# A change to a kernel

A Trainium2 kernel in raw Bass. Each change is traced through the code before it is run; then its result is given, and at the end why.

## The inputs

The reference program's inputs, by name, type and shape:

~~~text
L0_attn_embeddings: float32 [8, 256, 128]
L0_attn_Wq: float32 [16, 128, 8]
L0_attn_bq: float32 [16, 8]
L0_attn_Wk: float32 [16, 128, 8]
L0_attn_bk: float32 [16, 8]
L0_attn_Wv: float32 [16, 128, 8]
L0_attn_bv: float32 [16, 8]
L0_attn_Wo: float32 [128, 128]
L0_attn_bo: float32 [128]
L0_ffn_Wr: float32 [8, 128]
L0_ffn_br: float32 [8]
L0_ffn_W1: float32 [8, 512, 128]
L0_ffn_b1: float32 [8, 512]
L0_ffn_W2: float32 [8, 128, 512]
L0_ffn_b2: float32 [8, 128]
L0_ffn_gamma: float32 [128]
L0_ffn_beta: float32 [128]
L1_attn_miu_x: float32 [1, 1, 128]
L1_attn_lambda_: float32 [5, 1, 1, 128]
L1_attn_A_lora: float32 [128, 160]
L1_attn_B_lora: float32 [5, 32, 128]
L1_attn_td_miu: float32 [1, 1, 128]
L1_attn_td_A: float32 [128, 64]
L1_attn_td_B: float32 [64, 128]
L1_attn_u: float32 [2, 64]
L1_attn_Wr: float32 [128, 128]
L1_attn_Wk: float32 [128, 128]
L1_attn_Wv: float32 [128, 128]
L1_attn_Wg: float32 [128, 128]
L1_attn_Wo: float32 [128, 128]
L1_attn_gn_gamma: float32 [128]
L1_attn_gn_beta: float32 [128]
L1_ffn_theta: float32 [128, 128]
L1_ffn_phi: float32 [128, 128]
L1_ffn_theta_noise: float32 [128, 128]
L1_ffn_phi_noise: float32 [128, 128]
L2_attn_ln_gamma: float32 [128]
L2_attn_ln_beta: float32 [128]
L2_attn_w_qkv: float32 [128, 384]
L2_attn_b_qkv: float32 [384]
L2_attn_w_out: float32 [128, 128]
L2_attn_b_out: float32 [128]
L2_ffn_Wqkv: float32 [6, 128, 3072]
L2_ffn_q_scale: float32 [6, 64]
L2_ffn_k_scale: float32 [6, 64]
L2_ffn_Wo: float32 [6, 1024, 128]
L2_ffn_ln_g: float32 [6, 128]
L2_ffn_ln_b: float32 [6, 128]
L2_ffn_W1: float32 [6, 128, 682]
L2_ffn_b1: float32 [6, 682]
L2_ffn_W2: float32 [6, 341, 128]
L2_ffn_b2: float32 [6, 128]
L3_attn_Wqkv: float32 [128, 384]
L3_attn_Wout: float32 [128, 128]
L3_attn_bout: float32 [128]
L3_ffn_gate_kernel: float32 [128, 8]
L3_ffn_w0_kernel: float32 [8, 128, 256]
L3_ffn_w1_kernel: float32 [8, 128, 256]
L3_ffn_wo_kernel: float32 [8, 256, 128]
~~~

## The kernel

This version passes the check below. Parts that the changes do not touch are left out, as marked.

~~~python
from contextlib import ExitStack
import numpy as np
import concourse.bass as bass
from concourse import mybir
ALU = mybir.AluOpType
ACT = mybir.ActivationFunctionType
AX = mybir.AxisListType
F32 = mybir.dt.float32
BF16 = mybir.dt.bfloat16
U32 = mybir.dt.uint32
P = 128
D = 128
B, SEQ = 8, 256
TILES = B * SEQ // P
HALVES = SEQ // P
HEADS, DK = 16, 8
# ... lines 17 to 19 left out
class Signals:
# ... lines 21 to 23 left out
        self.per = per
# ... lines 25 to 27 left out
    def __call__(self, name, step, k=0):
        return self.sems[name], step * self.per[name] + (self.base[name] + k)
    def use(self, per):
        assert set(per) <= set(self.sems)
        self.per = per
# ... lines 33 to 45 left out
        self.eng, self.signals, self.name, self.step, self.n = eng, signals, name, step, 0
# ... lines 47 to 66 left out
NORM_SIGNALS = dict(norm_chain=1, moments=1, var=1, rstd=1, xn=1, xT_psum=1, xT=1)
class Norm:
    def __init__(self, chip, ctx, tiles, turned=True):
        self.tiles = tiles
        sb = lambda name, shape: ctx.enter_context(chip.nc.sbuf_tensor(chip.tag + "norm_" + name, shape, F32))
# ... lines 72 to 80 left out
def norm_vector(nc, dve, sig, m, step, source, target, used, which="", settled=()):
    T = m.tiles
# ... lines 83 to 100 left out
def norm_rstd(nc, pool, sig, chip, m, step, which=""):
    pool.wait_ge(*sig("var" + which, step, 1))
    nc.gpsimd.tensor_tensor(m.rstd[:, :], m.var[:, :], chip.minus_half[:, :].to_broadcast([P, m.tiles]), ALU.pow)\
# ... lines 104 to 119 left out
TWO_PI_2 = float(np.float32(np.round((TWO_PI - TWO_PI_1) * 2 ** 20) / 2 ** 20))
# ... lines 121 to 126 left out
        sb = lambda name, shape: ctx.enter_context(nc.sbuf_tensor("angle_" + name, shape, F32))
        parts, angle, turns = sb("parts", [P, 4, D]), sb("sum", [P, 2, D]), sb("turns", [P, 2, D])
        sig = chip.once
        sig.use(dict(loaded=64, chain=10, reduced=1, set=2, entered=16 * (L1_GROUPS + 1)))
# ... lines 131 to 170 left out
def stage_l1_ffn(chip, cossin):
    nc, sig = chip.nc, chip.loop
    sig.use(L1_FFN_SIGNALS)
    T = TILES // L1_GROUPS
    with ExitStack() as ctx:
        sb = lambda name, shape: ctx.enter_context(nc.sbuf_tensor(chip.tag + name, shape, F32))
# ... lines 177 to 246 left out
        def _(pool):
            for step in range(L1_GROUPS):
                pool.wait_ge(*sig("var", step, 1))
                nc.gpsimd.tensor_tensor(norm.rstd[:, of(step)], norm.var[:, of(step)], chip.minus_half[:, :].to_broadcast([P, T]), ALU.pow)\
# ... lines 251 to 274 left out
EXPERTS = 8
TOKEN_TILES = 4
LOADS = 4
def moe_signals(gated, chunks):
    per = dict(NORM_SIGNALS, logits=1, routed=1, top=1, gap=1, exp_gap=1, h_psum=EXPERTS * chunks,
               hidden=EXPERTS * chunks, o_psum=EXPERTS, mixed=EXPERTS, x=1 if gated else 2, route_chain=10)
    if gated:
        per.update(silu=EXPERTS * chunks)
    else:
        per.update(rwT_psum=1, rwT=1, bias_psum=1, based=1, moments2=1, var2=1, rstd2=1, out_chain=3)
    return per
def stage_moe(chip, level):
    nc, T = chip.nc, TOKEN_TILES
    sig, loaded = chip.loop, chip.once
# ... lines 289 to 296 left out
    with ExitStack() as ctx:
        sb = lambda name, shape, dt=F32: ctx.enter_context(nc.sbuf_tensor(chip.tag + name, shape, dt))
        ps = lambda name, shape: ctx.enter_context(nc.psum_tensor(chip.tag + name, shape, F32))
# ... lines 300 to 306 left out
        if not gated:
            b_gate, b_up, b_down = sb("b_gate", [P, EXPERTS]), sb("b_up", [P, EXPERTS, chunks]), sb("b_down", [EXPERTS, D])
            gamma, beta = sb("gamma", [P, D]), sb("beta", [P, D])
# ... lines 310 to 330 left out
        def _(sp):
            names = [("w_gate", w_gate), ("iota", iota)]
            if not gated:
                names += [("b_gate", b_gate), ("b_up", b_up), ("b_down", b_down), ("gamma", gamma), ("beta", beta)]
# ... lines 335 to 458 left out
        def _(pool):
            def deviation(step):
                pool.wait_ge(*sig("var", step, 1))
                nc.gpsimd.tensor_tensor(norm.rstd[:, of(step)], norm.var[:, of(step)], chip.minus_half[:, :].to_broadcast([P, T]), ALU.pow)\
                  .then_inc(sig["rstd"], 1)
            def second_deviation(step):
                pool.wait_ge(*sig("var2", step, 1))
                nc.gpsimd.tensor_tensor(rstd2[:, :], var2[:, :], chip.minus_half[:, :].to_broadcast([P, T]), ALU.pow)\
# ... lines 467 to 473 left out
        def _(dve):
            def statistics(step):
                first = of(step).start
                for t in range(T):
                    ins = nc.vector.bn_stats(norm.stats[:, first + t, :], x_of(step)[:, t, :])
                ins.then_inc(sig["norm_chain"], 1)
                sig.apart(dve, "norm_chain", step, 1)
                for t in range(T):
                    ins = nc.vector.bn_aggr(norm.moments[:, first + t, :], norm.stats[:, first + t, :])
# ... lines 483 to 485 left out
            def normalize(step):
# ... lines 487 to 491 left out
                first = of(step).start
                for t in range(T):
                    ins = nc.vector.tensor_scalar(xn[:, step % 2, t, :], x_of(step)[:, t, :], norm.moments[:, first + t, 0:1],
                                                  norm.rstd[:, first + t:first + t + 1], ALU.subtract, ALU.mult)
                ins.then_inc(sig["xn"], 1)
            def choose(step):
# ... lines 498 to 501 left out
                else:
                    ins = nc.vector.tensor_tensor(logits[:, :, :], lg, b_gate[:, :].rearrange("p (a e) -> p a e", a=1).to_broadcast([P, T, EXPERTS]), ALU.add)
# ... lines 504 to 514 left out
            def route(step, chain):
# ... lines 516 to 523 left out
                ids = iota[:, :].rearrange("p (a e) -> p a e", a=1).to_broadcast(every)
                chain(nc.vector.tensor_tensor(to, ids, indexf[:, :, 0:1].to_broadcast(every), ALU.is_equal))
                chain(nc.vector.tensor_tensor(pick[:, :, :], ids, indexf[:, :, 1:2].to_broadcast(every), ALU.is_equal))
                chain(nc.vector.tensor_tensor(to, to, weights[:, :, 0:1].to_broadcast(every), ALU.mult))
                chain(nc.vector.tensor_tensor(pick[:, :, :], pick[:, :, :], weights[:, :, 1:2].to_broadcast(every), ALU.mult))
# ... lines 529 to 569 left out
            def finish_mix(step, out):
# ... lines 571 to 575 left out
                out(nc.vector.tensor_tensor(mix, mix, gamma[:, :].rearrange("p (a d) -> p a d", a=1).to_broadcast(row), ALU.mult))
                nc.vector.tensor_tensor(mix, mix, beta[:, :].rearrange("p (a d) -> p a d", a=1).to_broadcast(row), ALU.add).then_inc(sig["x"], 1)
# ... lines 578 to 631 left out
def joined(a, prefix, parts):
    columns = []
    for name, width in parts:
        v = a.pop(prefix + name) if prefix + name in a else a[name]
        v = np.asarray(v, np.float32).reshape(v.shape[0], width)
        columns.append(np.concatenate([v, np.zeros((P - v.shape[0], width), np.float32)]))
    return np.concatenate(columns, axis=1)
GROUPS, BAND = 4, 32
PAIRS = HEADS // 2
ROOM = 3
# ... lines 642 to 653 stand in the diff
        per.update(heads=2, negmax=GROUPS, negmaxT=1, q_aug=2)
    if level == 2:
        per.update(norm_chain_a=1, moments_a=1, var_a=1, rstd_a=1, xn_a=1, residual=1)
    return per
def stage_attention(chip, level):
    nc, sig, once = chip.nc, chip.loop, chip.once
    causal, softmax = level != 2, level != 3
    cut = causal and softmax
    scale = float(DK) ** -0.5
    dram = chip.dram
    T = HALVES
# ... lines 665 to 670 stand in the diff
        pack = sb("pack", [P, sum(width for _, width in ATTN_PARTS[level])])
# ... lines 672 to 679 stand in the diff
        if level == 2:
            chip.tag, tag = chip.tag + "second_", chip.tag
            second_norm = Norm(chip, ctx, 2 * T, turned=False)
            chip.tag = tag
            x1 = sb("x1", [P, T, D])
        xn, xT = sb("xn", [P, T, D]), sb("xT", [P, SEQ])
        if softmax:
            q_heads, k_heads, q_aug = (sb(name, [P, ROOM, GROUPS, SEQ]) for name in ("q_heads", "k_heads", "q_aug"))
        else:
            flat, k_heads, turned = sb("flat", [P, ROOM, 4, SEQ]), sb("k_heads", [P, ROOM, 2, GROUPS, SEQ]), sb("turned", [P, 2, 2, SEQ])
        v = sb("v", [P, ROOM, T, HEADS, BAND])
# ... lines 691 to 696 stand in the diff
        duo = ps("duo", [P, 2, T * SEQ])
        pvT = ps("pvT", [P, 2, SEQ])
        turn = ps("turn", [P, 4 * P])
        tokens2 = lambda bank: bank[:, 0:SEQ].rearrange("p (t d) -> p t d", t=T)
        kinds2 = lambda bank: bank.rearrange("p (n s) -> p n s", n=2)
        runs = lambda step: 0 <= step < B
# ... lines 703 to 706 left out
        def _(sp):
            sp.dma_start(pack[:, :], dram[f"A{level}_pack"]).then_inc(once["loaded"], 16)
            sp.dma_start(masks[:, :], dram["masks"]).then_inc(once["loaded"], 16)
        @block.tensor
        def _(pe):
            def turn_free(*before):
                for name, step, count in before:
                    if runs(step) and name in sig.per:
                        pe.wait_ge(*sig(name, step, count))
                        return
            def duo_free(*before):
                for name, step, count in before:
                    if runs(step) and name in sig.per:
# ... lines 720 to 726 left out
            def project(step):
# ... lines 728 to 730 left out
                for n, w in enumerate([wq, wk] if softmax else [wq, wk, tiles["wq_swap"], tiles["wk_swap"]]):
                    ins = nc.tensor.matmul(duo[:, n // 2, (n % 2) * SEQ:(n % 2 + 1) * SEQ], w[:, :], xT[:, :], start=True, stop=True)
# ... lines 733 to 740 left out
            def first_score(step, g):
                if softmax and g % 2 == 0:
# ... lines 743 to 746 left out
                if cut:
                    for j in range(GROUPS):
                        nc.tensor.matmul(kinds2(quad[:, j, :])[:, :, 0:P], ident_bf[:, :],
                                         mask[:, :].rearrange("p (o s) -> p o s", o=1).to_broadcast([P, T, P]),
                                         start=True, stop=False, skip_group_check=True)
                for t in range(T):
                    for j in range(GROUPS):
                        band = slice(BAND * j, BAND * (j + 1))
                        if softmax:
                            query, key = q_heads[band, step % ROOM, g, :], k_heads[band, step % ROOM, g, :]
                        else:
                            query, key = flat[band, step % ROOM, 0, :], k_heads[band, step % ROOM, 0, g, :]
                        if cut:
                            ins = nc.tensor.matmul(quad[:, j, t * P:(2 * t + 1) * P], query[:, t * P:(t + 1) * P],
                                                   key[:, 0:(t + 1) * P], start=False, stop=True, skip_group_check=True)
                        else:
                            ins = nc.tensor.matmul(quad[:, j, t * SEQ:(t + 1) * SEQ], query[:, t * P:(t + 1) * P], key,
                                                   start=True, stop=True, skip_group_check=True)
# ... lines 765 to 770 left out
                    ins = nc.tensor.transpose(turn[:, t * P:(t + 1) * P], negmax[:, t, :], chip.ident[:, :])
                ins.then_inc(sig["negmaxT"], 1)
            def score(step, n):
                if softmax and n % 4 == 0:
                    pe.wait_ge(*sig("q_aug", step, n // 4 + 1))
# ... lines 776 to 786 stand in the diff
                        if softmax:
                            query, key = q_aug[band, step % ROOM, g, :], k_heads[band, step % ROOM, g, :]
                        else:
# ... lines 790 to 796 stand in the diff
                    pe.wait_ge(*once("set", 1))
                if g == 0:
                    pe.wait_ge(*sig("v", step, 1))
# ... lines 800 to 806 stand in the diff
                        ins = nc.tensor.matmul(pvT[BAND * j:BAND * (j + 1), g % 2, first:SEQ], v[:, step % ROOM, t, GROUPS * g + j, :],
                                               probs[:, GROUPS * g + j, t * SEQ:(t + 1) * SEQ - first], start=t == 0, stop=t == T - 1,
                                               skip_group_check=True)
                ins.then_inc(sig["pvT"], 1)
# ... lines 811 to 828 left out
            def body(s):
# ... lines 830 to 834 left out
                if runs(s - 1):
                    duo_free(("probs", s - 1, 1))
# ... lines 837 to 842 left out
                if runs(s - 1):
                    duo_free(("probs", s - 1, 2))
# ... lines 845 to 848 left out
                if runs(s - 1):
                    duo_free(("probs", s - 1, 3))
                    score(s - 1, 3)
                if runs(s + 1):
                    duo_free(("probs", s - 1, 4), ("probs", s - 1, 3), ("probs", s - 1, 2), ("probs", s - 1, 1), ("probs", s - 2, 8), ("probs", s - 2, 7), ("probs", s - 2, 6), ("probs", s - 2, 5), ("rope", s, 1), ("heads", s, 2), ("probs", s - 2, 4), ("probs", s - 2, 3), ("probs", s - 2, 2), ("probs", s - 2, 1), ("probs", s - 3, 8), ("probs", s - 3, 7), ("probs", s - 3, 6), ("probs", s - 3, 5))
# ... lines 854 to 864 left out
                if runs(s - 1):
                    duo_free(("rope", s + 1, 1), ("heads", s + 1, 2), ("probs", s - 1, 4))
# ... lines 867 to 869 left out
                if runs(s - 1):
                    duo_free(("probs", s - 1, 5))
# ... lines 872 to 877 left out
                if runs(s - 1):
                    duo_free(("probs", s - 1, 6))
                    score(s - 1, 6)
                if softmax and runs(s):
# ... lines 882 to 885 left out
                if runs(s - 1):
                    duo_free(("probs", s - 1, 7))
# ... lines 888 to 890 left out
                if runs(s):
                    duo_free(("probs", s - 1, 8), ("probs", s - 1, 7), ("probs", s - 1, 6), ("probs", s - 1, 5), ("rope", s + 1, 1), ("heads", s + 1, 2))
# ... lines 893 to 896 left out
        def _(act):
            def copy_xT(step):
# ... lines 899 to 903 left out
                if level == 2:
                    ins = nc.scalar.activation(xT[:, :], turn[:, 0:SEQ], ACT.Identity, bias=tiles["beta"][:, 0:1],
                                               scale=tiles["gamma"][:, 0:1])
# ... lines 907 to 909 left out
            def read_projection(step, half):
# ... lines 911 to 914 left out
                if softmax:
                    for g in (2 * half, 2 * half + 1):
                        for n, (to, bias) in enumerate(((q_heads, tiles["bq"]), (k_heads, tiles["bk"]))):
                            ins = nc.scalar.activation(to[:, step % ROOM, g, :], duo[:, 0, n * SEQ:(n + 1) * SEQ], ACT.Identity,
                                                       bias=bias[:, g:g + 1], scale=heads_of[:, g:g + 1])
                    ins.then_inc(sig["heads"], 1)
                else:
                    nc.scalar.activation(flat[:, step % ROOM, 0:2, :], kinds2(duo[:, 0, :]), ACT.Copy).then_inc(sig["flat"], 1)
# ... lines 923 to 928 left out
            def exponential(step, n):
# ... lines 930 to 932 left out
                to = probs[:, 2 * n:2 * n + 2, :]
                nc.scalar.activation(to, duo[:, :, 0:T * SEQ - (P if causal else 0)], ACT.Exp, scale=scale).then_inc(sig["probs"], 1)
# ... lines 935 to 943 left out
            def body(s):
# ... lines 945 to 948 left out
                if not softmax and runs(s):
# ... lines 950 to 958 left out
                if not softmax and runs(s):
# ... lines 960 to 966 left out
                if softmax and runs(s + 1):
                    read_projection(s + 1, 1)
                if not softmax and runs(s):
# ... lines 970 to 976 left out
                if not softmax and runs(s):
# ... lines 978 to 983 left out
        def _(pool):
            def power(m, step, which):
                pool.wait_ge(*sig("var" + which, step, 1))
                nc.gpsimd.tensor_tensor(m.rstd[:, of(step)], m.var[:, of(step)], chip.minus_half[:, :].to_broadcast([P, T]), ALU.pow)\
# ... lines 988 to 992 left out
            def add_bias(step):
                if step == 0:
                    pool.wait_ge(*once("loaded", 1))
                pool.wait_ge(*sig("xn", step, 1))
                xs = x_of(step)
                if level == 2:
                    nc.gpsimd.tensor_tensor(xs, xs, x1[:, :, :], ALU.add).then_inc(sig["residual"], 1)
# ... lines 1000 to 1005 stand in the diff
                    pool.wait_ge(*(sig("scores", step - ROOM + 1) if kind else sig("first_scores", step - ROOM + 1)))
                keys = flat[:, step % ROOM, 2 * kind + 1:2 * kind + 2, :].to_broadcast([P, GROUPS, SEQ])
                of_group = heads_of[:, :].rearrange("p (g o) -> p g o", o=1).to_broadcast([P, GROUPS, SEQ])
                nc.gpsimd.tensor_tensor(k_heads[:, step % ROOM, kind], keys, of_group, ALU.mult).then_inc(sig["k_heads"], 1)
            if softmax:
                nc.gpsimd.memset(negmax[:, :, :], 0.0).then_inc(once["set"], 1)
            nc.gpsimd.memset(v[:, :, :, :, :], 0.0).then_inc(once["set"], 1)
            if softmax:
                pool.wait_ge(*once("set", 0, 2))
                nc.gpsimd.memset(v[:, :, :, :, DK:DK + 1], 1.0).then_inc(once["set"], 1)
# ... lines 1016 to 1030 stand in the diff
            def statistics(m, source, step, which):
                if step > 1:
                    dve.wait_ge(*sig("rstd" + which, step - 1))
                first = of(step).start
                for t in range(T):
                    ins = nc.vector.bn_stats(m.stats[:, first + t, :], source[:, t, :])
                ins.then_inc(sig["norm_chain" + which], 1)
                sig.apart(dve, "norm_chain" + which, step, 1)
                for t in range(T):
                    ins = nc.vector.bn_aggr(m.moments[:, first + t, :], m.stats[:, first + t, :])
# ... lines 1041 to 1043 left out
            def normalize(m, source, target, step, which):
                dve.wait_ge(*sig("rstd" + which, step, 1))
                first = of(step).start
                for t in range(T):
                    ins = nc.vector.tensor_scalar(target[:, t, :], source[:, t, :], m.moments[:, first + t, 0:1],
                                                  m.rstd[:, first + t:first + t + 1], ALU.subtract, ALU.mult)
# ... lines 1050 to 1065 left out
            def copy_v(step):
# ... lines 1067 to 1072 left out
                vh = turn[:, 0:SEQ].rearrange("p (t h c) -> p t h c", t=T, c=DK)
                if softmax:
                    bias = tiles["bv"][:, :].rearrange("p (o h c) -> p o h c", o=1, c=DK).to_broadcast([P, T, HEADS, DK])
                    ins = nc.vector.tensor_tensor(v[:, step % ROOM, :, :, 0:DK], vh, bias, ALU.add)
                else:
                    ins = nc.vector.tensor_copy(v[:, step % ROOM, :, :, 0:DK], vh)
                ins.then_inc(sig["v"], 1)
            def rotate(step):
                if step == 0:
                    dve.wait_ge(*once("loaded", 1))
                cos, sin = (tiles["rope"][:, n:n + 1, :].to_broadcast([P, 2, SEQ]) for n in range(2))
                dve.wait_ge(*sig("proj", step, 1))
                dve.wait_ge(*sig("rope", step))
                nc.vector.tensor_tensor(turned[:, 1], kinds2(duo[:, 1, :]), sin, ALU.mult).then_inc(sig["rope_chain"], 1)
                dve.wait_ge(*sig("flat", step, 1))
                nc.vector.tensor_tensor(turned[:, 0], kinds2(duo[:, 0, :]), cos, ALU.mult).then_inc(sig["rope_chain"], 1)
                dve.wait_ge(*sig("rope_chain", step, 2))
                nc.vector.tensor_tensor(flat[:, step % ROOM, 2:4, :], turned[:, 0], turned[:, 1], ALU.add).then_inc(sig["rope"], 1)
            def reduce(step, g):
                if softmax:
# ... lines 1093 to 1097 left out
                    if causal:
# ... lines 1099 to 1119 left out
            def divide(step, half):
# ... lines 1121 to 1123 left out
                if softmax:
# ... lines 1125 to 1131 left out
                for t in range(T):
                    ins = nc.vector.tensor_tensor(context[:, t, 2 * half:2 * half + 2, :, :], weighed[:, 2 * t:2 * t + 2, :, 0:DK],
                                                  to[:, 2 * t:2 * t + 2].to_broadcast([P, 2, GROUPS, DK]), ALU.mult)
# ... lines 1135 to 1138 left out
                xs = x_of(step)
                nc.vector.tensor_tensor(xs, tokens2(turn), xs, ALU.add).then_inc(sig["x"], 1)
            def body(s):
                if runs(s + 3):
                    first_statistics(s + 3)
                if runs(s - 1):
                    reduce(s - 1, 3)
                if level == 2 and runs(s + 1):
                    second_normalize(s + 1)
                if runs(s - 3):
                    add_output(s - 3)
                if softmax and runs(s - 1):
                    add_negmax(s - 1, 0)
                if softmax and runs(s - 1):
                    add_negmax(s - 1, 1)
                if runs(s):
                    reduce(s, 0)
                if runs(s - 2):
                    divide(s - 2, 0)
                if runs(s + 2):
                    first_normalize(s + 2)
                if runs(s):
                    reduce(s, 1)
                if runs(s - 2):
                    divide(s - 2, 1)
                if level == 2 and runs(s + 2):
                    second_statistics(s + 2)
                if runs(s + 1):
                    copy_v(s + 1)
                if not softmax and runs(s + 1):
                    rotate(s + 1)
                if runs(s):
                    reduce(s, 2)
            for s in range(-3, B + 3):
                body(s)
            dve.wait_ge(*sig("x", B - 1, 1))
    sig.ended(B)
    once.ended(1)
RW_HEADS, HS = 2, 64
LORA_R, TD_R = 32, 64
MIXES = 5
LANES = P // LORA_R
KEYS = 32
INNER_LEVELS, OUTER_LEVELS = 6, 3
# ... lines 1183 to 1189 left out
RW_PARTS = [("miu_x", 1), ("lambda", MIXES), ("td_miu", 1), ("u", 1), ("gamma", 1), ("beta", 1), ("A", MIXES * LORA_R),
            ("B4", LANES * D), ("B5", D), ("td_A", TD_R), ("td_B", D), ("wr", D), ("wk", D), ("wv", D), ("wg", D), ("wo", D),
            ("level_masks", INNER_LEVELS * KEYS)]
def stage_rwkv(chip):
    nc, dram, sig, once = chip.nc, chip.dram, chip.loop, chip.once
    sig.use(RW_SIGNALS)
    once.use(dict(loaded=16, set=1))
    T = HALVES
    with ExitStack() as ctx:
        sb = lambda name, shape, dt=F32: ctx.enter_context(nc.sbuf_tensor(chip.tag + name, shape, dt))
        ps = lambda name, shape: ctx.enter_context(nc.psum_tensor(chip.tag + name, shape, F32))
        pack = sb("pack", [P, sum(width for _, width in RW_PARTS)])
        tiles = views(pack, RW_PARTS)
# ... lines 1203 to 1221 left out
        runs = lambda step: 0 <= step < B
# ... lines 1223 to 1231 left out
        def _(pe):
# ... lines 1233 to 1255 left out
            def project_lora(step):
# ... lines 1257 to 1260 left out
                for f in range(MIXES):
                    at = f % LANES * LORA_R
                    ins = nc.tensor.matmul(turn[at:at + LORA_R, f // LANES, :], tiles["A"][:, f * LORA_R:(f + 1) * LORA_R], xm[:, :],
                                           start=True, stop=True, skip_group_check=True)
# ... lines 1265 to 1292 left out
            def level(step, n):
# ... lines 1294 to 1304 left out
                for b in range(SEQ // KEYS if n < INNER_LEVELS else SEQ // (2 * half)):
                    first = KEYS * b if n < INNER_LEVELS else 2 * half * b
                    other = first if n < INNER_LEVELS else first + half
                    row, t = first % P, first // P
                    for h in range(RW_HEADS):
# ... lines 1310 to 1316 left out
                        ins = nc.tensor.matmul(to, keys[head(h), first:first + half], queries[head(h), other:other + half],
                                               start=True, stop=True, skip_group_check=True)
                ins.then_inc(sig["levels" if n < INNER_LEVELS else "outer_levels"], 1)
            def weigh(step):
# ... lines 1321 to 1327 left out
                for h in range(RW_HEADS):
                    by, vh = weights[:, step % 2, h, :, :], v[:, step % MORE, :, head(h)]
                    to = [y[:, t * P + HS * h:t * P + HS * (h + 1)] for t in range(T)]
                    nc.tensor.matmul(to[0], by[:, 0, :], vh[:, 0, :], start=True, stop=True, skip_group_check=True)
                    nc.tensor.matmul(to[1], by[:, 2, :], vh[:, 0, :], start=True, stop=False, skip_group_check=True)
                    ins = nc.tensor.matmul(to[1], by[:, 1, :], vh[:, 1, :], start=False, stop=True, skip_group_check=True)
# ... lines 1334 to 1399 left out
        def _(act):
# ... lines 1401 to 1465 left out
            def scale_y(step):
                act.wait_ge(*sig("ynT_psum", step, 1))
                act.wait_ge(*sig("gated", step))
                nc.scalar.activation(ynT[:, :], turn[:, 0, :], ACT.Identity, bias=tiles["beta"][:, 0:1],
                                     scale=tiles["gamma"][:, 0:1]).then_inc(sig["ynT"], 1)
# ... lines 1471 to 1494 left out
        def _(pool):
            def deviation(step):
# ... lines 1497 to 1499 left out
                nc.gpsimd.tensor_tensor(norm.rstd[:, of(step)], norm.var[:, of(step)], chip.minus_half[:, :].to_broadcast([P, T]), ALU.pow)\
                  .then_inc(sig["rstd"], 1)
            def add_xT(step):
# ... lines 1503 to 1505 left out
                nc.gpsimd.tensor_tensor(mixd[:, step % 2, :, :], mixd[:, step % 2, :, :],
                                        xT[:, step % MORE:step % MORE + 1, :].to_broadcast([P, MIXES, SEQ]), ALU.add).then_inc(sig["mixed"], 1)
# ... lines 1508 to 1514 left out
            def update_k(step, n):
# ... lines 1516 to 1523 left out
                nc.gpsimd.tensor_tensor(mine, mine, other.to_broadcast([P, SEQ >> n, 1 << (n - 1)]), ALU.mult)\
                  .then_inc(sig["k_update" if n < INNER_LEVELS else "k_outer"], 1)
            def y_deviation(step):
# ... lines 1527 to 1529 left out
                nc.gpsimd.tensor_tensor(y_rstd[:, step % 2, :], y_var[:, step % 2, :],
                                        chip.minus_half[:, :].to_broadcast([P, T * RW_HEADS]), ALU.pow).then_inc(sig["y_rstd"], 1)
# ... lines 1532 to 1558 left out
        def _(dve):
            def statistics(step):
# ... lines 1561 to 1563 left out
                first = of(step).start
                for t in range(T):
                    ins = nc.vector.bn_stats(norm.stats[:, first + t, :], x_of(step)[:, t, :])
                ins.then_inc(sig["norm_chain"], 1)
                sig.apart(dve, "norm_chain", step, 1)
                for t in range(T):
                    ins = nc.vector.bn_aggr(norm.moments[:, first + t, :], norm.stats[:, first + t, :])
# ... lines 1571 to 1573 left out
            def normalize(step):
# ... lines 1575 to 1577 left out
                first = of(step).start
                for t in range(T):
                    ins = nc.vector.tensor_scalar(xn[:, step % 2, t, :], x_of(step)[:, t, :], norm.moments[:, first + t, 0:1],
                                                  norm.rstd[:, first + t:first + t + 1], ALU.subtract, ALU.mult)
# ... lines 1582 to 1618 left out
            def update_r(step, n):
# ... lines 1620 to 1627 left out
                nc.vector.tensor_tensor(mine, mine, other.to_broadcast([P, SEQ >> n, 1 << (n - 1)]), ALU.mult)\
                  .then_inc(sig["r_update" if n < INNER_LEVELS else "r_outer"], 1)
            def mask(step):
# ... lines 1631 to 1633 left out
                by = tiles["level_masks"][:, :].rearrange("p (o x) -> p o x", o=1).to_broadcast([P, T, width])
# ... lines 1635 to 1676 left out
            def body(s):
                if runs(s - 3):
                    mask(s - 3)
# ... lines 1680 to 1725 left out
REACH = QBLOCK + WINDOW
# ... lines 1727 to 1739 left out
STACK_SIGNALS = dict(xsT=1, proj=CHUNKS + HALVES, square=CHUNKS, norm2=CHUNKS, half_turns=CHUNKS,
                     turn_sum=CHUNKS, clamped=CHUNKS, rnorm=CHUNKS, qk=CHUNKS, qkT_psum=2 * CHUNKS, qkT=2 * CHUNKS,
                     v=HALVES, vwin0=16 * VPIECES, vwin1=16 * VPIECES, scores=QUADS, negmax=QUADS, shifted=QUADS, probs=QUADS,
# ... lines 1743 to 1746 left out
def stage_stack(chip):
    nc, dram, att, layer_sig, once = chip.nc, chip.dram, chip.loop, chip.layer, chip.once
    once.use(dict(set=4, loaded=64, tables=DEPTH))
    with ExitStack() as ctx:
        sb = lambda name, shape, dt=F32: ctx.enter_context(nc.sbuf_tensor(chip.tag + name, shape, dt))
        ps = lambda name, shape: ctx.enter_context(nc.psum_tensor(chip.tag + name, shape, F32))
# ... lines 1753 to 1758 left out
        ident_bf, band = sb("ident_bf", [P, P], BF16), sb("band", [P, 2 * HALVES, REACH], BF16)
# ... lines 1760 to 1767 left out
        shifted, probs = sb("shifted", [P, 2, 2, 2 * HALVES, REACH]), sb("probs", [P, 2, 2, 2 * HALVES, REACH])
# ... lines 1769 to 1790 left out
        runs = lambda step: not isinstance(step, int) or 0 <= step < STEPS
# ... lines 1792 to 1801 left out
        with nc.Block() as block:
# ... lines 1803 to 1864 left out
            def _(sp):
                sp.dma_start(base[:, :, :, :], dram["T_base"]).then_inc(once["loaded"], 16)
                sp.dma_start(rows[:, :, :, :, :], dram["T_rows"]).then_inc(once["loaded"], 16)
                sp.dma_start(ident_bf[:, :], dram["ident_bf"]).then_inc(once["loaded"], 16)
# ... lines 1869 to 1874 left out
        att.ended(B, [name for name in STACK_ENTRY if name not in ("tok", "z")])
# ... lines 1876 to 1879 left out
        def _(sp):
# ... lines 1881 to 1901 left out
            with sp.Fori(0, DEPTH - 1) as layer:
                first = layer * B
# ... lines 1904 to 1919 left out
        def _(pe):
# ... lines 1921 to 1948 left out
            def score(step, m):
# ... lines 1950 to 1954 left out
                for h in range(2):
                    nc.tensor.matmul(score_psum[:, h, 0:2 * HALVES * REACH], ident_bf[:, :],
                                     band[:, :, :].rearrange("p t k -> p (t k)"), start=True, stop=False,
                                     skip_group_check=True)
# ... lines 1959 to 1972 left out
            def turn_probs(step, n):
                pe.wait_ge(*att("probs", step, n // 2 + 1))
# ... lines 1975 to 1980 left out
            def weigh(step, n):
# ... lines 1982 to 1985 left out
                for h in range(2):
                    for t in range(HALVES):
                        for c in range(2):
                            block = slice(c * QBLOCK, (c + 1) * QBLOCK)
                            ins = nc.tensor.matmul(pv[block, h, t, :], probsT[:, n % 2, h, t, block],
                                                   v_win[:, 2 * t + c, 2 * n + h, :], start=True, stop=True,
                                                   skip_group_check=True)
# ... lines 1993 to 2154 left out
        def _(act):
# ... lines 2156 to 2180 left out
            def exponential(step, m):
# ... lines 2182 to 2184 left out
                nc.scalar.activation(probs[:, m % 2], shifted[:, m % 2], ACT.Exp).then_inc(att["probs"], 1)
# ... lines 2186 to 2293 left out
        def _(pool):
# ... lines 2295 to 2300 left out
            def power(step, n):
# ... lines 2302 to 2308 left out
                nc.gpsimd.tensor_tensor(rnorm[:, n, :], clamped[:, n, :], chip.minus_half[:, :].to_broadcast([P, LH]), ALU.pow)\
                  .then_inc(att["rnorm"], 1)
            def scale(step, n):
# ... lines 2312 to 2314 left out
                nc.gpsimd.tensor_tensor(heads, heads, rnorm[:, n, :].rearrange("p (h o) -> p h o", o=1).to_broadcast([P, LH, LD]),
                                        ALU.mult).then_inc(att["qk"], 1)
            def deviation(step):
                pool.wait_ge(*att("var", step, 1))
                nc.gpsimd.tensor_tensor(rstd[:, :], var[:, :], chip.minus_half[:, :].to_broadcast([P, HALVES]), ALU.pow)\
# ... lines 2320 to 2355 left out
        def _(dve):
            def rotate(step, n):
# ... lines 2358 to 2370 left out
                nc.vector.tensor_tensor(out[:, 0], heads, cos.to_broadcast([P, LH, LD]), ALU.mult)
                for half in range(2):
                    to, source = (slice(0, LD // 2), slice(LD // 2, LD))[::1 if half == 0 else -1]
                    ins = nc.vector.tensor_tensor(out[:, 1, :, to], heads[:, :, source], sin[:, :, to].to_broadcast([P, LH, LD // 2]),
# ... lines 2375 to 2382 left out
            def shift(step, m):
# ... lines 2384 to 2388 left out
                if m > 1 or follows(step):
                    dve.wait_ge(*att("probs", step, m - 1))
                nc.vector.tensor_tensor(shifted[:, m % 2], scores, negmax[:, m % 2].to_broadcast([P, 2, 2 * HALVES, REACH]), ALU.add)\
                  .then_inc(att["shifted"], 1)
            def divide(step, n):
# ... lines 2394 to 2400 left out
                nc.vector.tensor_tensor(to, pv[:, :, :, 0:LD], rsum[:, n % 2].to_broadcast([P, 2, HALVES, LD]), ALU.mult)\
# ... lines 2402 to 2525 left out
        for number, (level, part) in enumerate(stages):
# ... lines 2527 to 2538 left out
        end.use(dict(loaded=16))
# ... lines 2540 to 2545 left out
def kernel(**inputs):
# ... lines 2547 to 2550 left out
    for name, a in layout(inputs).items():
        a = np.ascontiguousarray(a)
# ... lines 2553 to 2558 left out
def layout(inputs):
    w = {name: np.asarray(a) for name, a in inputs.items()}
    a = {"x": w["L0_attn_embeddings"], "ident": np.eye(P, dtype=np.float32)}
# ... lines 2562 to 2564 left out
    a["iota"] = rows(np.arange(EXPERTS, dtype=np.float32))
# ... lines 2566 to 2575 left out
    attention_layout(w, a, rows)
    rwkv_layout(w, a)
    stack_layout(w, a)
    return a
def attention_layout(w, a, rows):
# ... lines 2581 to 2587 stand in the diff
    a["heads_of"] = (row // DK == group).astype(np.float32)
    a["aug_of"] = (row == DK * ((group + 1) % GROUPS)).astype(np.float32)
    def of_heads(v, elsewhere=0.0):
        return np.where(a["heads_of"] > 0, mixed(v.reshape(1, D)).T, elsewhere).astype(np.float32)
# ... lines 2592 to 2605 left out
    a["A3_wq_swap"], a["A3_wk_swap"] = mixed(q3[:, pairs]), mixed(k3[:, pairs])
    a["A3_wo"], a["A3_bo"] = w["L3_attn_Wout"], rows(w["L3_attn_bout"])
    theta = np.power(np.float32(10000.0), (-2.0 * (np.arange(DK // 2, dtype=np.float32) - 1.0) / DK).astype(np.float32))
    angle = (np.arange(SEQ, dtype=np.float32)[:, None] * theta.astype(np.float32)[None, :]).astype(np.float64)
# ... lines 2610 to 2618 stand in the diff
    a["RW_miu_x"], a["RW_td_miu"], a["RW_u"] = (column(w["L1_attn_" + n]) for n in ("miu_x", "td_miu", "u"))
    a["RW_gamma"], a["RW_beta"] = column(w["L1_attn_gn_gamma"]), column(w["L1_attn_gn_beta"])
    a["RW_lambda"] = w["L1_attn_lambda_"].reshape(MIXES, D).T
    a["RW_A"] = w["L1_attn_A_lora"]
    lanes = np.zeros((LANES, LORA_R, LANES, D), np.float32)
# ... lines 2624 to 2628 left out
    key, query = np.arange(P)[:, None, None] % KEYS, np.arange(KEYS)[None, None, :]
    size = 1 << np.arange(INNER_LEVELS)[None, :, None]
    within = (key // size == query // size) & (key % size < size // 2) & (query % size >= size // 2)
    a["RW_level_masks"] = np.where(size == 1, key == query, within).astype(np.float32).reshape(P, INNER_LEVELS * KEYS)
    a["RW_pack"] = joined(a, "RW_", RW_PARTS)
def stack_layout(w, a):
# ... lines 2635 to 2640 left out
    w2 = np.zeros((depth, FF_CHUNKS * P, D), np.float32)
    w2[:, :FF] = t["W2"]
    a["T_w2"] = w2.reshape(depth, FF_CHUNKS, P, D).transpose(0, 2, 1, 3)
    b1 = np.zeros((depth, 2, FF_CHUNKS * P), np.float32)
    b1[:, :, :FF] = t["b1"].reshape(depth, 2, FF)
    b1 = b1.reshape(depth, 2 * FF_CHUNKS, P).transpose(0, 2, 1)
    a["T_cols"] = np.concatenate([b1] + [t[n][:, :, None] for n in ("ln_g", "ln_b", "b2")], axis=2)
    swap = lambda v: np.roll(v, LD // 2, axis=-1)
    scales = np.stack([t["q_scale"], swap(t["q_scale"]), t["k_scale"], swap(t["k_scale"])], axis=1)
    a["T_rows"] = np.broadcast_to(scales[None, :, :, None, :], (P, depth, 4, 1, LD))
    half = np.arange(0, LD, 2, dtype=np.float32)
    inv_freq = (1.0 / np.power(np.float32(10000.0), half / LD)).astype(np.float32)
    n = np.arange(SEQ, dtype=np.float32)
    freqs = (n[:, None] * inv_freq[None, :]).astype(np.float64)
    factor = ((half + 0.4 * LD) / (1.4 * LD)).astype(np.float64)[None, :] ** ((n - SEQ // 2) / (WINDOW // 2))[:, None]
    cos, sin, factor = (np.concatenate([v, v], axis=1) for v in (np.cos(freqs), np.sin(freqs), factor))
    sin = sin * np.where(np.arange(LD) < LD // 2, -1.0, 1.0)
    base = np.stack([8 * cos * factor, 8 * sin * factor, cos / factor, sin / factor])
    a["T_base"] = base.astype(np.float32).reshape(4, HALVES, P, LD).transpose(2, 0, 1, 3)
# ... lines 2660 to 2662 left out
    blocks = [np.where(seen & (key + QBLOCK * n >= 0), 0.0, MASKED) for n in range(BLOCKS)]
    band = np.stack([np.concatenate(blocks[2 * t:2 * t + 2], axis=0) for t in range(HALVES)], axis=1)
    a["T_band"] = np.tile(band, (1, 2, 1)).astype(mybir.dt.np(BF16))
~~~

## The check

Each version is built for the chip and then run in the instruction-level simulator with its race detector on. The run must end, and the outputs must be finite and agree with the reference within bounds. A version can fail by a data race, a semaphore race, a deadlock, NaN or inf, wrong values, a read of memory that it has not written, or a refusal by the build. The simulator fills memory that was never written with NaN and refuses most reads of bytes that still belong to an earlier tile.

## Change 1, to the kernel above

~~~diff
--- before.py
+++ after.py
@@ -642,12 +642,14 @@
 _every = [("wq", D), ("wk", D), ("wv", D), ("heads_of", GROUPS)]
 _softmax = [("bq", GROUPS), ("bk", GROUPS), ("aug_of", GROUPS), ("bv", D)]
 _last = [("bo", D), ("wo", D)]
-ATTN_PARTS = {0: _every + _softmax + _last, 2: [("gamma", 1), ("beta", 1)] + _every + _softmax + _last,
-              3: _every + [("wq_swap", D), ("wk_swap", D), ("rope", 2 * SEQ)] + _last}
+ATTN_PARTS = {0: _every + _softmax + [("limits", P)] + _last, 2: [("gamma", 1), ("beta", 1)] + _every + _softmax + _last,
+              3: _every + [("wq_swap", D), ("wk_swap", D), ("rope", 2 * SEQ), ("limits", P)] + _last}
 def attention_signals(level):
     per = dict(norm_chain=1, moments=1, var=1, rstd=1, xn=1, based=1, xT_psum=1, xT=1, proj=1, v_psum=1, v=1,
                first_scores=GROUPS, scores=PAIRS, probs=PAIRS, pvT=GROUPS, ctxr=2, ctx_psum=2, ctx_chain=2,
                context=2, ctxT_psum=1, ctxT=1, out_psum=1, x=1)
+    if level != 2:
+        per.update(kept=PAIRS)
     if level == 3:
         per.update(flat=1, rope=1, rope_chain=2, k_heads=2, den_probs=GROUPS, den=GROUPS)
     else:
@@ -665,6 +667,7 @@
     sig.use(attention_signals(level))
     once.use(dict(loaded=32, set=3 if softmax else 1))
     drained = "negmax" if softmax else "den_probs"
+    usable = "kept" if causal else "probs"
     with ExitStack() as ctx:
         sb = lambda name, shape, dt=F32: ctx.enter_context(nc.sbuf_tensor(chip.tag + name, shape, dt))
         ps = lambda name, shape: ctx.enter_context(nc.psum_tensor(chip.tag + name, shape, F32))
@@ -672,8 +675,8 @@
         tiles = views(pack, ATTN_PARTS[level])
         if not softmax:
             tiles["rope"] = tiles["rope"].rearrange("p (n s) -> p n s", n=2)
-        masks = sb("masks", [P, 3 * P], BF16)
-        ident_bf, mask, maskT = (masks[:, n * P:(n + 1) * P] for n in range(3))
+        masks = sb("masks", [P, 2 * P], BF16)
+        ident_bf, mask = (masks[:, n * P:(n + 1) * P] for n in range(2))
         wq, wk, wv, wo, bo = (tiles[n] for n in ("wq", "wk", "wv", "wo", "bo"))
         heads_of = tiles["heads_of"]
         first_norm = Norm(chip, ctx, 2 * T, turned=False)
@@ -691,6 +694,7 @@
         negmax = sb("negmax", [P, T, P]) if softmax else None
         den_exp, den = (None, None) if softmax else (sb("den_exp", [P, 2, GROUPS, T, SEQ]), sb("den", [P, 3, T, HEADS]))
         probs = sb("probs", [P, HEADS, T * SEQ - (P if causal else 0)])
+        diagonals = probs[:, :, :].rearrange("p h (b s) -> p h b s", s=P)[:, :, 0:3:2, :]
         ctxr = sb("ctxr", [P, 2, 2 * SEQ])
         rden, context, ctxT = sb("rden", [P, 2, 2 * T, GROUPS, 1]), sb("context", [P, T, GROUPS, GROUPS, DK]), sb("ctxT", [P, SEQ])
         quad = ps("quad", [P, GROUPS, T * SEQ])
@@ -776,11 +780,6 @@
                 elif n == 0:
                     pe.wait_ge(*sig("k_heads", step, 2))
                 g, heads = n // 2, (2 * (n % 2), 2 * (n % 2) + 1)
-                if causal:
-                    for side in range(2):
-                        nc.tensor.matmul(kinds2(duo[:, side, :])[:, :, 0:P], ident_bf[:, :],
-                                         maskT[:, :].rearrange("p (o s) -> p o s", o=1).to_broadcast([P, T, P]),
-                                         start=True, stop=False, skip_group_check=True)
                 for t in range(T):
                     for side, j in enumerate(heads):
                         band = slice(BAND * j, BAND * (j + 1))
@@ -790,7 +789,7 @@
                             query, key = flat[band, step % ROOM, 2, :], k_heads[band, step % ROOM, 1, g, :]
                         first = t * P if causal else 0
                         ins = nc.tensor.matmul(duo[:, side, t * SEQ:(t + 1) * SEQ - first], key[:, t * P:(t + 1) * P],
-                                               query[:, first:SEQ], start=not causal, stop=True, skip_group_check=True)
+                                               query[:, first:SEQ], start=True, stop=True, skip_group_check=True)
                 ins.then_inc(sig["scores"], 1)
             def weigh(step, g):
                 if step == 0 and g == 0:
@@ -800,7 +799,7 @@
                     pe.wait_ge(*sig("ctxr", step))
                 elif g == 2:
                     pe.wait_ge(*sig("ctxr", step, 1))
-                pe.wait_ge(*sig("probs", step, 2 * g + 2))
+                pe.wait_ge(*sig(usable, step, 2 * g + 2))
                 for t in range(T):
                     first = t * P if causal else 0
                     for j in range(GROUPS):
@@ -1000,6 +999,12 @@
                     pool.wait_ge(*sig("residual", step, 1))
                 nc.gpsimd.tensor_tensor(xs, xs, bo[:, :].rearrange("p (a d) -> p a d", a=1).to_broadcast([P, T, D]), ALU.add)\
                   .then_inc(sig["based"], 1)
+            def keep_past(step, n):
+                pool.wait_ge(*sig("probs", step, n + 1))
+                own = diagonals[:, 2 * n:2 * n + 2]
+                limits = tiles["limits"].rearrange("p (h t s) -> p h t s", h=1, t=1).to_broadcast([P, 2, T, P])
+                nc.gpsimd.tensor_tensor(own, own, limits, ALU.min)\
+                  .then_inc(sig["kept"], 1)
             def only_heads(step, kind):
                 pool.wait_ge(*(sig("rope", step, 1) if kind else sig("flat", step, 1)))
                 if step >= ROOM:
@@ -1016,15 +1021,31 @@
             def body(s):
                 if not softmax and runs(s):
                     only_heads(s, 0)
+                if causal and runs(s - 2):
+                    keep_past(s - 2, 7)
+                if causal and runs(s - 1):
+                    keep_past(s - 1, 0)
+                if causal and runs(s - 1):
+                    keep_past(s - 1, 1)
+                if not softmax and runs(s):
+                    only_heads(s, 1)
+                if causal and runs(s - 1):
+                    keep_past(s - 1, 2)
                 if runs(s + 3):
                     deviation(s + 3)
-                if not softmax and runs(s):
-                    only_heads(s, 1)
+                if causal and runs(s - 1):
+                    keep_past(s - 1, 3)
                 if runs(s + 2):
                     add_bias(s + 2)
+                if causal and runs(s - 1):
+                    keep_past(s - 1, 4)
                 if level == 2 and runs(s + 3):
                     second_deviation(s + 3)
-            for s in range(-3, B):
+                if causal and runs(s - 1):
+                    keep_past(s - 1, 5)
+                if causal and runs(s - 1):
+                    keep_past(s - 1, 6)
+            for s in range(-3, B + 2):
                 body(s)
         @block.vector
         def _(dve):
@@ -2581,7 +2602,7 @@
     bf16 = mybir.dt.np(BF16)
     a["ident_bf"] = np.eye(P, dtype=np.float32).astype(bf16)
     above = np.triu(np.full((P, P), MASKED, np.float32), 1)
-    a["mask"], a["maskT"] = above.astype(bf16), np.ascontiguousarray(above.T).astype(bf16)
+    a["mask"] = above.astype(bf16)
     pairs = np.arange(D) ^ 1
     mixed = lambda v: v.reshape(-1, GROUPS, GROUPS, DK).transpose(0, 2, 1, 3).reshape(v.shape)
     row, group = np.arange(P)[:, None] % BAND, np.arange(GROUPS)[None, :]
@@ -2610,9 +2631,10 @@
     sign = np.tile([-1.0, 1.0], DK // 2)
     tables = [np.repeat(np.cos(angle), 2, axis=1), np.repeat(np.sin(angle), 2, axis=1) * sign]
     a["A3_rope"] = np.stack([np.tile(t, HEADS).astype(np.float32).T for t in tables], axis=1)
+    a["A0_limits"] = a["A3_limits"] = np.where(above.T < 0, 0.0, np.inf).astype(np.float32)
     for level, parts in ATTN_PARTS.items():
         a[f"A{level}_pack"] = joined(a, f"A{level}_", parts)
-    a["masks"] = np.concatenate([a["ident_bf"], a.pop("mask"), a.pop("maskT")], axis=1)
+    a["masks"] = np.concatenate([a["ident_bf"], a.pop("mask")], axis=1)
     del a["heads_of"], a["aug_of"]
 def rwkv_layout(w, a):
     column = lambda v: v.reshape(D, 1)
~~~

### Trace

1. The diff, hunk by hunk.
 - `ATTN_PARTS`: levels 0 and 3 gain `("limits", P)`, 128 more columns of `pack`.
 - `attention_signals`: `kept=PAIRS` (8) for level != 2.
 - `usable` is "kept" if causal, else "probs".
 - `masks` shrinks from 3*P to 2*P bf16; `maskT` goes.
 - `diagonals` is a view of `probs`.
 - `score`: the mask matmuls on `duo` go, and the others get `start=True`.
 - `weigh`: waits on `usable`.
 - Pool: new `keep_past`, in-place min on `probs`; body reordered, range to B + 2.
 - Layout: `limits` arrays added, `maskT` dropped.

2. Geometry of `diagonals`. For causal levels `probs` is [128, 16, 384]. With `s=P` there are 3 blocks of 128, and `0:3:2` takes blocks 0 and 2. In `score`, t=0 writes columns 0..255 (keys 0..127, queries 0..255), so block 0 is the diagonal tile. t=1 has first=128 and writes 256..383 (keys and queries 128..255), so block 2 is the other diagonal tile. Block 1 is wholly allowed. The old mask covered `kinds2(...)[:, :, 0:P]`, offsets 0 and 256: the same tiles. At level 2, 512/128 = 4 blocks and the slice still exists, unused.

3. Values of `limits`. `above` is negative where column > row. `above.T` is negative where row > column. Rows are keys on the partitions of `probs` and columns are queries, so 0 falls on key > query and inf elsewhere. min(p, 0) is 0 for p >= 0, and min(p, inf) is p. That equals exp of a masked score. Orientation is right.

4. Can the unmasked exp overflow? At level 3 there is no row max in either path, and the denominators already exponentiate scores from an unmasked `first_score` (`cut` is false there). At level 0 `first_score` still masks, so a future score may exceed the subtracted max; overflow needs an excess near 88 after `scale`, unlikely for normalised inputs. Even +inf would become 0 under the min, not NaN. The level 0 denominator is the ones column of `v` against `probs`, which `weigh` reads after the min. Values hold.

5. PSUM bits in `score`. `duo[:, side, :]` is 512 fp32, one bank per side. The t=0 and t=1 matmuls now each carry `start=True` on disjoint columns 0..255 and 256..383. The Trainium skill (PSUM) says such a matmul clears bits over the whole bank but not data. Nothing accumulates afterwards, so t=0's data survives. Within one call a side takes one j, hence one row tile per bank. The next n uses another row tile, and `duo_free(("probs", s - 1, n))` stands between, since ACT must have read the bank first. No bank sees two row tiles at once.

6. Data before first read: who writes `limits`? `joined` pops `A0_limits` and `A3_limits`, reshaped [128, 128], and SP's DMA fills `pack`. Pool's `add_bias(0)` at s=-2 waits `once("loaded", 1)`, 32 above the base, both DMAs. The first `keep_past` is at s=1, later on the same queue. `masks` in DRAM is now 2*P columns, matching the tile. Net SBUF change is +512-256 bytes per partition.

7. Orders around `probs`. `keep_past(step, n)` waits probs >= n+1, then touches heads 2n and 2n+1, exactly what exponential n wrote. `weigh(step, g)` reads heads 4g..4g+3, pairs 2g and 2g+1, and waits kept 2g+2. For g=0 that is 2; for g=3 it is 8. Pool issues n=0..7 in order. Does ACT of the next step overwrite `probs` under Pool's write? Its guard is in left-out lines 930-932, but it must already hold against PE's read, and PE's read now follows `kept`. The chain passes through.

8. Counts and loop end. Pool body(1): keep_past(0,0) to (0,6); body(2): keep_past(0,7), then step 1. At s=8: keep_past(6,7), then (7,0..6). At s=9 (range ends at B+1): keep_past(7,7). Eight per step, 64 in all, matching `kept=8`. Other calls are guarded by `runs`. Whether the semaphore set contains `kept` is decided in left-out lines, though `use` asserts it; a set built from these dictionaries gains it at once.

9. Does Pool's order close a cycle? Middle trip s=3 at level 0: keep_past(1,7), (2,0), (2,1), (2,2), deviation(6), (2,3), add_bias(5), (2,4)... `deviation(6)` needs var(6), from `first_statistics(6)` at the head of DVE body(3). `add_bias(5)` needs xn(5), after DVE's `reduce(3, 0)` and `divide(1, 0)`. `divide(1, 0)` concerns half 0 of step 1, whose kept counts lie in Pool body(2), before. `reduce(3, 0)` needs first_score(3, 0) on PE. A cycle would arise, for one, if PE met weigh(2, 2), which needs kept 6, before that first score. PE's exact places are in left-out lines; the printed scores for step 2 run through n=7 in that body and weigh(2, 2) cannot precede exponentials of pairs 4 and 5. No printed line shows the cycle.

10. Level 3's move: `only_heads(s, 1)` now follows keep_past(s-1, 1), which needs probs(s-1, 2). Those come from score(s-1, 0..1), which need k_heads of step s-1, made a trip earlier. `only_heads(s, 0)` ahead of keep_past(s-2, 7) needs flat(s); project(s) is printed in PE body(s-1) before score(s-2, 4), so no loop arises.

11. Legality of the min. All operands are SBUF fp32 on GpSimd, three free dimensions (steps 384, 256, 1; limits with steps 0, 0, 1). In and out are the same view, element for element. Partition dimension is 128 throughout.

12. The infinity itself. `np.inf` enters an input and `pack`; once loaded, only `keep_past` reads those columns, and the result is finite. The check asks for finite outputs. Whether the simulator refuses an inf merely loaded is not shown by any printed line; the Trainium skill does not say. This stays the main doubt.

13. Weighing. No certain fault emerged. The riskiest new access is Pool's in-place write of `probs`, closed by the wait on probs n+1 before it and `pe.wait_ge(*sig(usable, step, 2 * g + 2))` after it. Remaining doubts are the inf constant and the unseen PE order. A pass is expected.

Verdict before the run: it passes the check (chance of passing: 66 in 100).

### Result

The version was refused by the build.

~~~text
AssertionError: tensor_tensor on nc.gpsimd: min with in0 dt.float32, in1 dt.float32 and out dt.float32 has no Pool-engine datapath: with a floating-point out the Pool engine runs only pow, or add, subtract and mult on floating-point inputs (neuron-cc: NCC_IBIR766 "the Pool engine only supports pow/add/subtract/mult for float TensorTensor", or NCC_IXCG966 / NCC_IXCG083 when in0 is a 32- or 64-bit integer); use nc.vector.tensor_tensor
  line 982, in stage_attention: @block.gpsimd
  line 1049, in _: body(s)
  line 1027, in body: keep_past(s - 1, 0)
  line 1006, in keep_past: nc.gpsimd.tensor_tensor(own, own, limits, ALU.min)\
~~~

## Trying a fix

The build refuses the first Pool `keep_past(0, 0)`: `own`, `limits` and the output are float32, and for a float output a `tensor_tensor` on Pool runs only pow, add, subtract and mult. The change set this off with `nc.gpsimd.tensor_tensor(own, own, limits, ALU.min)`; the other printed Pool tensor operations use pow, add or mult. A repair has to zero the diagonal entries with key > query and leave the rest exact. A product does so with limits of 0 and 1, since p * 0 is 0 for finite p. Both places must change, because mult by the old `np.inf` would destroy allowed entries. `nc.vector.tensor_tensor` would allow min, but all eight calls per step would have to be placed in the DVE order; mult keeps the work on Pool, with its waits and counts.

~~~diff
--- before.py
+++ after.py
@@ -1004,5 +1004,5 @@
                 own = diagonals[:, 2 * n:2 * n + 2]
                 limits = tiles["limits"].rearrange("p (h t s) -> p h t s", h=1, t=1).to_broadcast([P, 2, T, P])
-                nc.gpsimd.tensor_tensor(own, own, limits, ALU.min)\
+                nc.gpsimd.tensor_tensor(own, own, limits, ALU.mult)\
                   .then_inc(sig["kept"], 1)
             def only_heads(step, kind):
@@ -2632,5 +2632,5 @@
     tables = [np.repeat(np.cos(angle), 2, axis=1), np.repeat(np.sin(angle), 2, axis=1) * sign]
     a["A3_rope"] = np.stack([np.tile(t, HEADS).astype(np.float32).T for t in tables], axis=1)
-    a["A0_limits"] = a["A3_limits"] = np.where(above.T < 0, 0.0, np.inf).astype(np.float32)
+    a["A0_limits"] = a["A3_limits"] = np.where(above.T < 0, 0.0, 1.0).astype(np.float32)
     for level, parts in ATTN_PARTS.items():
         a[f"A{level}_pack"] = joined(a, f"A{level}_", parts)
~~~

Float mult is in the message's list, and 0 and 1 give exact results for finite exponentials. The input no longer carries an infinity. Shapes, counts and space stay. The new risk is at level 0: a future score far above the masked maximum could make exp infinite, and inf * 0 is NaN; that needs an excess near 88 and is unlikely. A deadlock in the unseen PE order may still have been hidden by the build's refusal. A pass is more likely. Chance of passing: 77 in 100.

The patched version passed the check.

The run confirms that float32 `ALU.mult` builds on Pool and that the patched order, counts and values pass; it was not run on a chip. The patch cures the fault and keeps the masking on Pool. It gives up one property of the min: an infinite exponential on a future key became 0, whereas inf * 0 is NaN. The risk is not at level 0 alone: at level 3 too the future scores now reach `ACT.Exp` unmasked, and no printed line subtracts a row maximum there. The check's inputs gave no such NaN. No other printed line needs mending.

## Why change 1 failed

The rule comes from the build's message and concerns the pair of engine and operation: with floating-point data, a `tensor_tensor` on Pool may only use an operation on a short list, whatever its shape, waits or values. Step 11 tested all but the operation.

Before the change no printed Pool line touched `probs`. PE placed the mask in `duo` through `maskT`, and ACT's exponential then made the future entries zero.

The Trainium skill's GPSIMD page lists "Elementwise add/mul/max on a tile" as merely slower on that engine. That row does not name min and reads more permissively than the message, which decides here.

On a chip. The build refuses this version, so no program exists and nothing reaches a chip.

The trace in hindsight. Step 11 went wrong. It judged "All operands are SBUF fp32 on GpSimd, three free dimensions", checking memory, dtype, strides and partitions but never the operation `ALU.min` against the engine. The printed Pool calls gave a hint: before the change none used a min, so it needed its own check.

Step 10 also overstates: it says project(s) is "printed" in PE's `body`; only a `duo_free` under `runs(s + 1)` is printed, so that placement is an inference. Step 9 overstates in the same way with "the printed scores for step 2 run through n=7 in that body": the only printed calls are `score(s - 1, 3)` and `score(s - 1, 6)`, and the others are inferred from the `duo_free` lines. The patched version keeps Pool's order and passed, so no deadlock lay behind the refusal. The loop counts in step 8 and the tile geometry in step 2 recount correctly.

Step 12 doubted `np.inf`. The build stopped first, so that doubt was not run, and the patched version has 1.0 in its place. Step 4's remark that +inf would become 0 holds for the min and not for the product.

To carry over. When a change puts a new floating-point `tensor_tensor` on `nc.gpsimd`, check the ALU operation itself against what Pool accepts for a float output (pow, add, subtract, mult by this message), as well as memory, dtype and strides.
